# Column-sum pass on ScalarE gets two alternating scratch rows and a per-instruction semaphore; DMA addresses on the sync queue are computed ahead of their waits

A Trainium2 kernel in raw Bass, reviewed for correctness before it was run.

## The reference

~~~python
import numpy as np
import jax
import jax.numpy as jnp
def _softmax(x, axis=-1):
    return jax.nn.softmax(x, axis=axis)
def _gelu(x):
    return jax.nn.gelu(x, approximate=True)
def _silu(x):
    return jax.nn.silu(x)
def _sigmoid(x):
    return jax.nn.sigmoid(x)
def _layernorm(x, axis=-1, eps=1e-05):
    m = jnp.mean(x, axis=axis, keepdims=True)
    v = jnp.var(x, axis=axis, keepdims=True)
    return (x - m) / jnp.sqrt(v + eps)
def _scatter_add(tgt, idx, src, axis=0):
    return tgt.at[idx].add(src)
def _segment_sum(src, seg, n):
    return jax.ops.segment_sum(src, seg, n)
kernel_name = 'mk_adj_seq_d1_adj_r2_d5cb7f'
def setup_inputs(seed: int=0):
    np.random.seed(seed)
    _w = jnp.asarray
    def _rec_inputs():
        import jax
        import jax.numpy as jnp
        _gk = jax.random.key(seed)
        x = -0.0005207 + 1.001 * jax.random.normal(jax.random.fold_in(_gk, 1), (8192, 128), jnp.float32)
        _a = jax.random.bernoulli(jax.random.fold_in(_gk, 2), 0.000244141, (8192, 8192))
        _a = jnp.logical_or(_a, jnp.swapaxes(_a, -1, -2))
        _a = jnp.logical_or(_a, jnp.eye(8192, dtype=bool))
        _af = _a.astype(jnp.float32)
        _af = _af * jax.random.uniform(jax.random.fold_in(_gk, 3), (8192, 8192), jnp.float32, 0.05, 1)
        adj = _af
        return (x, adj)
    x, adj = _rec_inputs()
    def _L0_gnn_setup():
        import jax, jax.numpy as jnp
        import numpy as np
        N = 4096
        D = 128
        LN_EPS = 1e-05
        key = jax.random.key(seed)
        k1, k2, k3, k4 = jax.random.split(key, 4)
        inp = jax.random.normal(k1, (N, D), dtype=jnp.float32)
        adj = jax.random.uniform(k2, (N, N), dtype=jnp.float32)
        weight = jax.random.normal(k3, (D, D), dtype=jnp.float32) * (1.0 / np.sqrt(D))
        self_weight = jax.random.normal(k4, (D, D), dtype=jnp.float32) * (1.0 / np.sqrt(D))
        bias = jnp.zeros((D,), dtype=jnp.float32)
        ln_gamma = jnp.ones((D,), dtype=jnp.float32)
        ln_beta = jnp.zeros((D,), dtype=jnp.float32)
        return {'input': inp, 'adj': adj, 'weight': weight, 'self_weight': self_weight, 'bias': bias, 'ln_gamma': ln_gamma, 'ln_beta': ln_beta}
    _L0_gnn_all = _L0_gnn_setup()
    _L0_gnn_in = {k: v for k, v in _L0_gnn_all.items() if k in ('weight', 'self_weight', 'bias', 'ln_gamma', 'ln_beta')}
    del _L0_gnn_all
    return {'x': x, 'adj': adj, 'L0_gnn_weight': _L0_gnn_in['weight'], 'L0_gnn_self_weight': _L0_gnn_in['self_weight'], 'L0_gnn_bias': _L0_gnn_in['bias'], 'L0_gnn_ln_gamma': _L0_gnn_in['ln_gamma'], 'L0_gnn_ln_beta': _L0_gnn_in['ln_beta']}
def reference(x, adj, L0_gnn_weight, L0_gnn_self_weight, L0_gnn_bias, L0_gnn_ln_gamma, L0_gnn_ln_beta):
    import jax
    import jax.numpy as jnp
    def _L0_gnn_ref(input, adj, weight, self_weight, bias, ln_gamma, ln_beta):
        import jax, jax.numpy as jnp
        import numpy as np
        N = 4096
        D = 128
        LN_EPS = 1e-05
        deg = jnp.sum(adj, axis=0) + 1.0
        dinv = deg ** (-0.5)
        adj_ = dinv[:, None] * adj * dinv[None, :]
        support = input @ weight
        out = adj_ @ support + input @ self_weight + bias
        out = jax.nn.relu(out) + input
        mu = jnp.mean(out, axis=-1, keepdims=True)
        var = jnp.mean((out - mu) ** 2, axis=-1, keepdims=True)
        return (out - mu) * jax.lax.rsqrt(var + LN_EPS) * ln_gamma + ln_beta
    x = _L0_gnn_ref(x, adj, L0_gnn_weight, L0_gnn_self_weight, L0_gnn_bias, L0_gnn_ln_gamma, L0_gnn_ln_beta)
    return x
_drawn_inputs = setup_inputs
def setup_inputs(seed=0):
    import zlib
    import numpy as np
    out = dict(_drawn_inputs(seed))
    spreads = {'L0_gnn_bias': (0.0, 0.1), 'L0_gnn_ln_gamma': (1.0, 0.2), 'L0_gnn_ln_beta': (0.0, 0.1)}
    factors = {}
    for name, (base, spread) in spreads.items():
        noise = np.random.default_rng([zlib.crc32(name.encode()), seed]).standard_normal(out[name].shape)
        drawn = base * np.exp(spread * noise) if base else spread * noise
        out[name] = jnp.asarray(drawn.astype(out[name].dtype))
    for name, factor in factors.items():
        out[name] = (out[name] * factor).astype(out[name].dtype)
    return out
~~~

## The kernel before

This version failed with a data race:

~~~text
RaceCondition: Single-core race (core 0)
WRITE(junk) without proper synchronization with prior op WRITE(junk) which is Activation instruction #1, but this WRITE is only synchronized with Activation instructions through #0.
Prior Instruction I-1524 : ACT Activation wait:S[transposed]>=R[Activation_tmp_1521] out=[dt.bfloat16@junk_set:[[512, 128], [1, 512]], dt.float32@partial_set:[[64, 128], [1, 1]]] in=[dt.float32@store_set+7168:[[36864, 128], [1, 512]], 0, 1, 0] func=ActivationFunctionType.Copy 
Current Instruction I-1525 : ACT Activation out=[dt.bfloat16@junk_set:[[512, 128], [1, 512]], dt.float32@partial_set+16:[[64, 128], [1, 1]]] in=[dt.float32@store_set+16384:[[36864, 128], [1, 512]], 0, 1, 0] func=ActivationFunctionType.Copy 
~~~

~~~python
from contextlib import ExitStack, contextmanager
import concourse.bass as bass
from concourse import mybir
F32 = mybir.dt.float32
BF16 = mybir.dt.bfloat16
ALU = mybir.AluOpType
ACT = mybir.ActivationFunctionType
AX_X = mybir.AxisListType.X
P = 128
SQ = 32
QUARTERS = P // SQ
ROWS = 512
PLANES = 4
COLS = P * PLANES
SPARE = 2
STAGES = 4
KEPT = 4
EPS = 1e-5
@contextmanager
def steps(engine, start, end, step):
    with engine.Fori(0, (end - start) // step) as i:
        yield i * step + start
def gcn_kernel(nc, x, adj, weight, self_weight, bias, gamma, beta, out):
    N, D = x.shape
    assert D == P and N % COLS == 0 and ROWS == COLS
    BLOCKS = N // COLS
    H = N // ROWS
    CHUNKS = BLOCKS * H
    SETS = ROWS // SQ
    ADDED = H - KEPT
    LAST = BLOCKS - 1
    FIXED = H - SPARE
    AHEAD = H + SPARE
    assert H % STAGES == 0 and KEPT == STAGES and LAST % 2 == 1 and SPARE == 2 and FIXED > H - STAGES
    adj_view = adj.rearrange("(h s r) (k a c) -> k h a r s c", s=SETS, r=SQ, a=QUARTERS, c=COLS // QUARTERS)
    x_view = x.rearrange("(k p b) d -> k p (b d)", p=P, b=PLANES)
    out_view = out.rearrange("(k p b) d -> k p (b d)", p=P, b=PLANES)
    with ExitStack() as ctx:
        def sb(name, shape, dt=F32):
            return ctx.enter_context(nc.sbuf_tensor(name, shape, dt))
        def sem(name):
            return ctx.enter_context(nc.semaphore(name))
        store = sb("store", [P, PLANES, (H + SPARE) * ROWS])
        staging = sb("staging", [P, STAGES, SETS * P])
        agg = sb("agg", [P, ADDED, ROWS])
        xs = sb("xs", [P, 2, PLANES, D])
        partial = sb("partial", [P, PLANES, H])
        degree = sb("degree", [P, PLANES])
        minus_half = sb("minus_half", [P, PLANES])
        dinv = sb("dinv", [P, BLOCKS, PLANES])
        junk = sb("junk", [P, ROWS], BF16)
        spare = staging[:, :, :].rearrange("p s f -> p (s f)")
        used = [0]
        def carve(n):
            used[0] += n
            assert used[0] <= STAGES * SETS * P
            return spare[:, used[0] - n:used[0]]
        def planes(ap):
            return ap.rearrange("p (b d) -> p b d", b=PLANES)
        w_sb, ws_sb, ident = carve(D), carve(D), carve(P)
        bias_sb, gamma_sb, beta_sb = carve(D), carve(D), carve(D)
        x_row = [planes(carve(COLS)) for _ in range(4)]
        x_t = [planes(carve(COLS)) for _ in range(2)]
        agg_f = [carve(ROWS) for _ in range(4)]
        pre = [planes(carve(COLS)) for _ in range(2)]
        res = [planes(carve(COLS)) for _ in range(2)]
        stats = [carve(6 * PLANES).rearrange("p (b s) -> p b s", b=PLANES) for _ in range(2)]
        mean_var = [carve(2 * PLANES).rearrange("p (b s) -> p b s", b=PLANES) for _ in range(2)]
        var_eps = [carve(PLANES) for _ in range(2)]
        rstd = [carve(PLANES) for _ in range(2)]
        shift = [carve(PLANES) for _ in range(2)]
        bank = [ctx.enter_context(nc.psum_tensor(f"bank{i}", [P, ROWS], F32)) for i in range(8)]
        kept = bank[:KEPT]
        product = bank[KEPT:]
        xt_ps, self_ps, aggw_ps = bank[0], bank[1], bank[2]
        staged = [sem(f"staged{i}") for i in range(STAGES)]
        x_loaded = [sem(f"x_loaded{i}") for i in range(2)]
        transposed = sem("transposed")
        summed = sem("summed")
        degree_ready = sem("degree_ready")
        reduced = sem("reduced")
        dinv_ready = sem("dinv_ready")
        scaled = sem("scaled")
        multiplied = sem("multiplied")
        added = sem("added")
        half_set = sem("half_set")
        const_loaded = sem("const_loaded")
        ident_zero = sem("ident_zero")
        ident_ready = sem("ident_ready")
        xf_loaded = [sem(f"xf_loaded{i}") for i in range(4)]
        agg_done = sem("agg_done")
        xt_done = sem("xt_done")
        xt_copied = sem("xt_copied")
        self_done = sem("self_done")
        aggw_done = sem("aggw_done")
        self_read = sem("self_read")
        pre_done = sem("pre_done")
        relu_done = sem("relu_done")
        stats_done = sem("stats_done")
        mv_done = sem("mv_done")
        var_done = sem("var_done")
        rstd_done = sem("rstd_done")
        shift_done = sem("shift_done")
        normed = sem("normed")
        gained = sem("gained")
        finished = sem("finished")
        stored = [sem(f"stored{i}") for i in range(2)]
        def row_chunk(t):
            return (t + FIXED) % H if isinstance(t, int) else t - SPARE
        def place(h, par):
            return h + SPARE * par if isinstance(h, int) and h >= FIXED else h
        block = ctx.enter_context(nc.Block())
        @block.sync
        def _(sp):
            def load(k, h, u, leaves=None):
                start = h * (ROWS * N) + k * COLS
                if leaves is not None:
                    start = sp.snap(start)
                    sp.wait_ge(transposed, leaves)
                for a in range(QUARTERS):
                    first = adj_view[0, 0, a]
                    src = bass.AP(tensor=first.tensor, offset=first.offset + start, ap=first.ap)
                    dst = staging[SQ * a:SQ * a + SQ, u, :].rearrange("p (s c) -> p s c", s=SETS)
                    sp.dma_start(dst, src).then_inc(staged[u], 16)
            def block_loads(k, first=False):
                for u in range(STAGES):
                    load(k, row_chunk(u), u, leaves=None if first else k * H + (u + 1 - STAGES))
                with steps(sp, STAGES, H, STAGES) as t:
                    for u in range(STAGES):
                        load(k, row_chunk(t + u), u, leaves=k * H + t + (u + 1 - STAGES))
            block_loads(0, first=True)
            with steps(sp, 1, BLOCKS, 1) as k:
                block_loads(k)
            with steps(sp, 0, H, 2) as f:
                for u in range(2):
                    sp.wait_ge(finished, f + (u + 1))
                    sp.dma_start(out_view[bass.ds(f + u, 1)].rearrange("k p c -> (k p) c"),
                                 res[u][:, :, :].rearrange("p b d -> p (b d)")).then_inc(stored[u], 16)
            for u in range(2):
                sp.wait_ge(stored[u], 16 * (H // 2))
        @block.gpsimd
        def _(pool):
            def x_block(k, par, first=False):
                if not first:
                    pool.wait_ge(multiplied, (k - 1) * H)
                pool.dma_start(xs[:, par].rearrange("p b d -> p (b d)"),
                               x_view[bass.ds(k, 1)].rearrange("k p c -> (k p) c")).then_inc(x_loaded[par], 16)
            def power(k):
                pool.wait_ge(degree_ready, k + 1)
                nc.gpsimd.tensor_tensor(dinv[:, bass.ds(k, 1), :].rearrange("p k b -> p (k b)"), degree[:, :],
                                        minus_half[:, :], ALU.pow).then_inc(dinv_ready, 1)
            nc.gpsimd.memset(minus_half[:, :], -0.5).then_inc(half_set, 1)
            x_block(0, 0, first=True)
            x_block(1, 1, first=True)
            nc.gpsimd.memset(agg[:, :, :], 0.0).then_inc(added, ADDED)
            pool.wait_ge(half_set, 1)
            power(0)
            power(1)
            with steps(pool, 2, BLOCKS, 2) as k:
                for par in range(2):
                    x_block(k + par, par)
                    power(k + par)
            pool.wait_ge(transposed, CHUNKS)
            for dst, src in ((w_sb, weight[:, :]), (ws_sb, self_weight[:, :]),
                             (bias_sb, bias.partition_broadcast(P)), (gamma_sb, gamma.partition_broadcast(P)),
                             (beta_sb, beta.partition_broadcast(P))):
                pool.dma_start(dst, src).then_inc(const_loaded, 16)
            for f in range(4):
                pool.dma_start(x_row[f].rearrange("p b d -> p (b d)"), x_view[f]).then_inc(xf_loaded[f], 16)
            nc.gpsimd.memset(ident, 0.0).then_inc(ident_zero, 1)
            pool.wait_ge(ident_zero, 1)
            nc.gpsimd.affine_select(out=ident, in_=ident, compare_op=ALU.not_equal, fill=1.0, base=0,
                                    pattern=[[-1, P]], channel_multiplier=1).then_inc(ident_ready, 1)
            pool.wait_ge(const_loaded, 5 * 16)
            beta_b = beta_sb.unsqueeze(1).to_broadcast([P, PLANES, D])
            def finish(f, u, load):
                v = u % 2
                pool.wait_ge(var_done, f + 1)
                nc.gpsimd.tensor_tensor(rstd[v], var_eps[v], minus_half[:, :], ALU.pow).then_inc(rstd_done, 1)
                pool.wait_ge(gained, f + 1)
                nc.gpsimd.tensor_tensor(res[v], res[v], beta_b, ALU.add).then_inc(finished, 1)
                if load:
                    pool.dma_start(x_row[u].rearrange("p b d -> p (b d)"),
                                   x_view[bass.ds(f + 4, 1)].rearrange("k p c -> (k p) c")).then_inc(xf_loaded[u], 16)
            with steps(pool, 0, H - 4, 4) as f:
                for u in range(4):
                    finish(f + u, u, True)
            for u in range(4):
                finish(H - 4 + u, u, False)
        @block.tensor
        def _(pe):
            def chunk(k, h, u, par, first=False, bank_free=None):
                dst = product[u] if bank_free else kept[u]
                if bank_free == "added":
                    pe.wait_ge(added, (k + 1) * ADDED + (h - KEPT - STAGES + 1))
                if bank_free == "collected":
                    pe.wait_ge(agg_done, h - STAGES + 1)
                rows = bass.ds(place(h, par) * ROWS, ROWS)
                for b in range(PLANES):
                    mm = nc.tensor.matmul(dst[:, :], xs[:, par, b, :], store[:, b, rows],
                                          start=(b == 0 and bool(bank_free or first)), stop=(b == PLANES - 1),
                                          skip_group_check=not bank_free)
                mm.then_inc(multiplied, 1)
            def column_block(k, par, first=False):
                pe.wait_ge(scaled, k + 1)
                for u in range(KEPT):
                    chunk(k, u, u, par, first=first)
                with steps(pe, KEPT, H - STAGES, STAGES) as h:
                    for u in range(STAGES):
                        chunk(k, h + u, u, par, bank_free="added")
                for u in range(STAGES):
                    chunk(k, H - STAGES + u, u, par, bank_free="added")
            column_block(0, 0, first=True)
            with steps(pe, 1, LAST, 2) as k:
                column_block(k, 1)
                column_block(k + 1, 0)
            def turn_x(f, u):
                pe.wait_ge(xf_loaded[u], 16 * (f // 4) + 16)
                for b in range(PLANES):
                    mm = nc.tensor.transpose(xt_ps[:, b * P:b * P + P], x_row[u][:, b, :], ident)
                mm.then_inc(xt_done, 1)
            def dense_terms(f, u):
                v = u % 2
                pe.wait_ge(xt_copied, f + 1)
                if not (isinstance(f, int) and f == 0):
                    pe.wait_ge(self_read, f)
                for b in range(PLANES):
                    mm = nc.tensor.matmul(self_ps[:, b * D:b * D + D], x_t[v][:, b, :], ws_sb, start=True, stop=True)
                mm.then_inc(self_done, 1)
                pe.wait_ge(agg_done, f + 1)
                if not (isinstance(f, int) and f == 0):
                    pe.wait_ge(pre_done, f)
                rows = agg_f[u].rearrange("p (m b) -> p b m", b=PLANES)
                for b in range(PLANES):
                    mm = nc.tensor.matmul(aggw_ps[:, b * D:b * D + D], rows[:, b, :], w_sb, start=True, stop=True)
                mm.then_inc(aggw_done, 1)
            pe.wait_ge(scaled, BLOCKS)
            for u in range(KEPT):
                chunk(LAST, u, u, 1)
            pe.wait_ge(const_loaded, 5 * 16)
            pe.wait_ge(ident_ready, 1)
            pe.wait_ge(agg_done, KEPT)
            for u in range(4):
                turn_x(u, u)
                chunk(LAST, KEPT + u, u, 1, bank_free="added")
                dense_terms(u, u)
            with steps(pe, 4, H - KEPT - 4, 4) as f:
                for u in range(4):
                    turn_x(f + u, u)
                    chunk(LAST, f + (KEPT + u), u, 1, bank_free="collected")
                    dense_terms(f + u, u)
            for u in range(4):
                f = H - KEPT - 4 + u
                turn_x(f, u)
                chunk(LAST, f + KEPT, u, 1, bank_free="collected")
                dense_terms(f, u)
            for u in range(4):
                turn_x(H - 4 + u, u)
                dense_terms(H - 4 + u, u)
        @block.scalar
        def _(act):
            def sum_chunk(k, t, par):
                act.wait_ge(transposed, k * H + t + 1)
                rows = bass.ds(place(row_chunk(t), par) * ROWS, ROWS)
                for b in range(PLANES):
                    last = nc.scalar.activation(junk[:, :], store[:, b, rows], ACT.Copy,
                                                accum_out=partial[:, b, bass.ds(t, 1)])
                last.then_inc(summed, 1)
            with steps(act, 0, BLOCKS, 2) as k:
                for par in range(2):
                    act.wait_ge(degree_ready, k + par)
                    for u in range(STAGES):
                        sum_chunk(k + par, u, par)
                    with steps(act, STAGES, H, STAGES) as t:
                        for u in range(STAGES):
                            sum_chunk(k + par, t + u, par)
            def copy_xt(f, u):
                act.wait_ge(xt_done, f + 1)
                nc.scalar.activation(x_t[u % 2], xt_ps[:, :].rearrange("p (b m) -> p b m", b=PLANES),
                                     ACT.Copy).then_inc(xt_copied, 1)
            def normalise(f, u):
                v = u % 2
                act.wait_ge(shift_done, f + 1)
                if not (isinstance(f, int) and f < 2):
                    act.wait_ge(stored[v], 16 * (f // 2))
                for b in range(PLANES):
                    last = nc.scalar.activation(res[v][:, b, :], pre[v][:, b, :], ACT.Identity,
                                                scale=rstd[v][:, b:b + 1], bias=shift[v][:, b:b + 1])
                last.then_inc(normed, 1)
            copy_xt(0, 0)
            for f in range(2):
                copy_xt(f + 1, f + 1)
                normalise(f, f)
            with steps(act, 2, H - 2, 2) as f:
                for u in range(2):
                    copy_xt(f + (u + 1), u + 1)
                    normalise(f + u, u)
            copy_xt(H - 1, 1)
            normalise(H - 2, 0)
            normalise(H - 1, 1)
        @block.vector
        def _(dve):
            def transpose(k, t, par):
                u = t % STAGES
                dve.wait_ge(staged[u], (k * (H // STAGES) + t // STAGES + 1) * (16 * QUARTERS))
                at = place(row_chunk(t), par) * ROWS
                dst = store[:, :, at:at + ROWS].rearrange("p b (s r) -> p s b r", r=SQ)
                src = staging[:, u, :].rearrange("p (s c b) -> p s b c", s=SETS, b=PLANES)
                nc.vector.transpose(dst, src).then_inc(transposed, 1)
            def scale_block(k, par):
                dve.wait_ge(summed, k * H + H)
                if not (isinstance(k, int) and k == 0):
                    dve.wait_ge(dinv_ready, k)
                nc.vector.tensor_reduce(degree[:, :], partial[:, :, :], AX_X, ALU.add).then_inc(reduced, 1)
                dve.wait_ge(reduced, k + 1)
                nc.vector.tensor_scalar(degree[:, :], degree[:, :], 1.0, None, ALU.add).then_inc(degree_ready, 1)
                dve.wait_ge(x_loaded[par], (k // 2) * 16 + 16)
                dve.wait_ge(dinv_ready, k + 1)
                d = dinv[:, bass.ds(k, 1), :].rearrange("p k b -> p (k b)").unsqueeze(2).to_broadcast([P, PLANES, D])
                nc.vector.tensor_tensor(xs[:, par], xs[:, par], d, ALU.mult).then_inc(scaled, 1)
            def add(k, h, u):
                dve.wait_ge(multiplied, k * H + h + 1)
                dve.wait_ge(added, k * ADDED + (h - KEPT + 1))
                a = agg[:, bass.ds(h - KEPT, 1), :].rearrange("p h r -> p (h r)")
                nc.vector.tensor_tensor(a, a, product[u][:, :], ALU.add).then_inc(added, 1)
            def refill(k, h, par):
                dve.wait_ge(multiplied, k * H + h + 1)
                t = h + AHEAD - H
                if t < H:
                    transpose(k + 1, t, 1 - par)
                else:
                    transpose(k + 2, t - H, par)
            def column_block(k, par, last=False):
                for h in range(H):
                    if h >= KEPT:
                        add(k, h, h % STAGES)
                    if h == FIXED:
                        scale_block(k + 1, 1 - par)
                    if not (last and h >= FIXED):
                        refill(k, h, par)
            for t in range(H):
                transpose(0, t, 0)
            for t in range(SPARE):
                transpose(1, t, 1)
            scale_block(0, 0)
            with steps(dve, 0, LAST - 1, 2) as k:
                column_block(k, 0)
                column_block(k + 1, 1)
            column_block(LAST - 1, 0, last=True)
            bias_b = bias_sb.unsqueeze(1).to_broadcast([P, PLANES, D])
            gamma_b = gamma_sb.unsqueeze(1).to_broadcast([P, PLANES, D])
            def collect(h, u):
                dve.wait_ge(multiplied, LAST * H + h + 1)
                if isinstance(h, int) and h < KEPT:
                    nc.vector.tensor_copy(agg_f[u], kept[u][:, :]).then_inc(agg_done, 1)
                    return
                dve.wait_ge(aggw_done, h - 4 + 1)
                a = agg[:, bass.ds(h - KEPT, 1), :].rearrange("p h r -> p (h r)")
                nc.vector.tensor_tensor(agg_f[u], a, product[u][:, :], ALU.add).then_inc(agg_done, 1)
            def pre_norm(f, u):
                v = u % 2
                if not (isinstance(f, int) and f < 2):
                    dve.wait_ge(normed, f - 1)
                dve.wait_ge(self_done, f + 1)
                nc.vector.tensor_tensor(pre[v], planes(self_ps[:, :]), bias_b, ALU.add).then_inc(self_read, 1)
                dve.wait_ge(self_read, f + 1)
                dve.wait_ge(aggw_done, f + 1)
                for b in range(PLANES):
                    scale = dinv[:, bass.ds(f, 1), b:b + 1].rearrange("p k b -> p (k b)")
                    last = nc.vector.scalar_tensor_tensor(pre[v][:, b, :], aggw_ps[:, b * D:b * D + D], scale,
                                                          pre[v][:, b, :], ALU.mult, ALU.add)
                last.then_inc(pre_done, 1)
            def moments(f, u, more):
                v = u % 2
                dve.wait_ge(pre_done, f + 1)
                nc.vector.scalar_tensor_tensor(pre[v].rearrange("p b d -> p (b d)"),
                                               pre[v].rearrange("p b d -> p (b d)"), 0.0,
                                               x_row[u].rearrange("p b d -> p (b d)"),
                                               ALU.max, ALU.add).then_inc(relu_done, 1)
                dve.wait_ge(relu_done, f + 1)
                for b in range(PLANES):
                    last = nc.vector.bn_stats(stats[v][:, b, :], pre[v][:, b, :])
                last.then_inc(stats_done, 1)
                dve.wait_ge(stats_done, f + 1)
                if more:
                    collect(f + KEPT, u)
                for b in range(PLANES):
                    last = nc.vector.bn_aggr(mean_var[v][:, b, :], stats[v][:, b, :])
                last.then_inc(mv_done, 1)
                dve.wait_ge(mv_done, f + 1)
                nc.vector.tensor_scalar(var_eps[v], mean_var[v][:, :, 1], EPS, None, ALU.add).then_inc(var_done, 1)
            def shift_of(f, u):
                v = u % 2
                dve.wait_ge(rstd_done, f + 1)
                nc.vector.scalar_tensor_tensor(shift[v], mean_var[v][:, :, 0], -1.0, rstd[v],
                                               ALU.mult, ALU.mult).then_inc(shift_done, 1)
            def gain(f, u):
                dve.wait_ge(normed, f + 1)
                nc.vector.tensor_tensor(res[u % 2], res[u % 2], gamma_b, ALU.mult).then_inc(gained, 1)
            def output(f, u, more=True):
                pre_norm(f, u)
                moments(f, u, more)
                if not (isinstance(f, int) and f == 0):
                    gain(f - 1, (u - 1) % 2)
                shift_of(f, u)
            for h in range(KEPT):
                collect(h, h)
            dve.wait_ge(const_loaded, 5 * 16)
            for f in range(4):
                output(f, f)
            with steps(dve, 4, H - KEPT, 4) as f:
                for u in range(4):
                    output(f + u, u)
            for u in range(4):
                output(H - 4 + u, u, more=False)
            gain(H - 1, 1)
_INS = ["x", "adj", "L0_gnn_weight", "L0_gnn_self_weight", "L0_gnn_bias", "L0_gnn_ln_gamma", "L0_gnn_ln_beta"]
_OUTS = [((8192, 128), "float32")]
def kernel(**inputs):
    import numpy as _np
    import concourse.bacc as _bacc
    from concourse import mybir as _mybir
    from concourse.bass_utils import run_bass_kernel_spmd as _run
    nc = _bacc.Bacc("TRN2", target_bir_lowering=False, num_devices=1)
    arrays, args = {}, []
    for name in _INS:
        a = _np.ascontiguousarray(inputs[name])
        arrays[f"in_{name}_dram"] = a
        args.append(nc.dram_tensor(f"in_{name}_dram", a.shape, _mybir.dt.from_np(a.dtype), kind="ExternalInput").ap())
    for i, (shape, dtype) in enumerate(_OUTS):
        dt = _mybir.dt.from_np(_np.dtype(dtype))
        args.append(nc.dram_tensor(f"out_{i}_dram", shape, dt, kind="ExternalOutput").ap())
    gcn_kernel(nc, *args)
    r = _run(nc, [arrays], core_ids=[0])
    return r.results[0]["out_0_dram"]
~~~

## The change

The ScalarE column sums write their unwanted elementwise result to a scratch tile. That tile now has two halves, and each activation waits on `summed` until the earlier user of its half has completed. `summed` therefore counts activations instead of chunks, the block loop is peeled so that the very first activations need no wait, and VectorE's wait is rescaled to match. On the sync queue the source and destination offsets are put into registers before the semaphore wait, so that each DMA can be issued as soon as its wait is met.

~~~diff
--- before.py
+++ after.py
@@ -19,8 +19,10 @@
 @contextmanager
 def steps(engine, start, end, step):
     with engine.Fori(0, (end - start) // step) as i:
         yield i * step + start
+def moved(ap, by):
+    return bass.AP(tensor=ap.tensor, offset=ap.offset + by, ap=ap.ap)
 def gcn_kernel(nc, x, adj, weight, self_weight, bias, gamma, beta, out):
     N, D = x.shape
     assert D == P and N % COLS == 0 and ROWS == COLS
     BLOCKS = N // COLS
@@ -47,9 +49,9 @@
         partial = sb("partial", [P, PLANES, H])
         degree = sb("degree", [P, PLANES])
         minus_half = sb("minus_half", [P, PLANES])
         dinv = sb("dinv", [P, BLOCKS, PLANES])
-        junk = sb("junk", [P, ROWS], BF16)
+        junk = sb("junk", [P, 2, ROWS], BF16)
         spare = staging[:, :, :].rearrange("p s f -> p (s f)")
         used = [0]
         def carve(n):
             used[0] += n
@@ -115,12 +117,12 @@
             def load(k, h, u, leaves=None):
                 start = h * (ROWS * N) + k * COLS
                 if leaves is not None:
                     start = sp.snap(start)
+                    sp.lower_val(start * 4)
                     sp.wait_ge(transposed, leaves)
                 for a in range(QUARTERS):
-                    first = adj_view[0, 0, a]
-                    src = bass.AP(tensor=first.tensor, offset=first.offset + start, ap=first.ap)
+                    src = moved(adj_view[0, 0, a], start)
                     dst = staging[SQ * a:SQ * a + SQ, u, :].rearrange("p (s c) -> p s c", s=SETS)
                     sp.dma_start(dst, src).then_inc(staged[u], 16)
             def block_loads(k, first=False):
                 for u in range(STAGES):
@@ -132,10 +134,11 @@
             with steps(sp, 1, BLOCKS, 1) as k:
                 block_loads(k)
             with steps(sp, 0, H, 2) as f:
                 for u in range(2):
+                    rows = sp.snap((f + u) * (ROWS * D))
                     sp.wait_ge(finished, f + (u + 1))
-                    sp.dma_start(out_view[bass.ds(f + u, 1)].rearrange("k p c -> (k p) c"),
+                    sp.dma_start(moved(out_view[0], rows),
                                  res[u][:, :, :].rearrange("p b d -> p (b d)")).then_inc(stored[u], 16)
             for u in range(2):
                 sp.wait_ge(stored[u], 16 * (H // 2))
         @block.gpsimd
@@ -258,23 +261,29 @@
                 turn_x(H - 4 + u, u)
                 dense_terms(H - 4 + u, u)
         @block.scalar
         def _(act):
-            def sum_chunk(k, t, par):
+            def sum_chunk(k, t, par, first=False):
                 act.wait_ge(transposed, k * H + t + 1)
                 rows = bass.ds(place(row_chunk(t), par) * ROWS, ROWS)
                 for b in range(PLANES):
-                    last = nc.scalar.activation(junk[:, :], store[:, b, rows], ACT.Copy,
-                                                accum_out=partial[:, b, bass.ds(t, 1)])
-                last.then_inc(summed, 1)
-            with steps(act, 0, BLOCKS, 2) as k:
-                for par in range(2):
-                    act.wait_ge(degree_ready, k + par)
+                    if not (first and b < 2):
+                        act.wait_ge(summed, (k * H + t) * PLANES + (b - 1))
+                    nc.scalar.activation(junk[:, b % 2, :], store[:, b, rows], ACT.Copy,
+                                         accum_out=partial[:, b, bass.ds(t, 1)]).then_inc(summed, 1)
+            def sum_block(k, par, first=False):
+                if not first:
+                    act.wait_ge(degree_ready, k)
+                for u in range(STAGES):
+                    sum_chunk(k, u, par, first=first and u == 0)
+                with steps(act, STAGES, H, STAGES) as t:
                     for u in range(STAGES):
-                        sum_chunk(k + par, u, par)
-                    with steps(act, STAGES, H, STAGES) as t:
-                        for u in range(STAGES):
-                            sum_chunk(k + par, t + u, par)
+                        sum_chunk(k, t + u, par)
+            sum_block(0, 0, first=True)
+            with steps(act, 1, LAST, 2) as k:
+                sum_block(k, 1)
+                sum_block(k + 1, 0)
+            sum_block(LAST, 1)
             def copy_xt(f, u):
                 act.wait_ge(xt_done, f + 1)
                 nc.scalar.activation(x_t[u % 2], xt_ps[:, :].rearrange("p (b m) -> p b m", b=PLANES),
                                      ACT.Copy).then_inc(xt_copied, 1)
@@ -307,9 +316,9 @@
                 dst = store[:, :, at:at + ROWS].rearrange("p b (s r) -> p s b r", r=SQ)
                 src = staging[:, u, :].rearrange("p (s c b) -> p s b c", s=SETS, b=PLANES)
                 nc.vector.transpose(dst, src).then_inc(transposed, 1)
             def scale_block(k, par):
-                dve.wait_ge(summed, k * H + H)
+                dve.wait_ge(summed, (k + 1) * (H * PLANES))
                 if not (isinstance(k, int) and k == 0):
                     dve.wait_ge(dinv_ready, k)
                 nc.vector.tensor_reduce(degree[:, :], partial[:, :, :], AX_X, ALU.add).then_inc(reduced, 1)
                 dve.wait_ge(reduced, k + 1)
~~~

## The check

The check is the build for the chip, then a run in the instruction-level simulator with its race detector on. The run must end, and the outputs must be finite and agree with the reference within bounds. The ways it can end:

A. it passes
B. a data race: two accesses to the same memory (SBUF, PSUM or DRAM) that nothing orders, a PSUM bank conflict among them
C. a semaphore race: a wait that different increments can meet, or an increment or clear that is not ordered with a wait and can change what the wait sees
D. deadlock or hang: instructions wait on each other for ever, whether the build finds the cycle, the simulator stops, or the run times out
E. NaN or inf turns up in an output or on the way
F. wrong values: finite, but they differ from the reference by more than the check allows
G. a read of memory that was never written or still holds another tile's data, or an access out of bounds
H. the build refuses the kernel: no space, an operand or instruction that the hardware rules do not allow, or a check of the builder such as low-precision accumulation
I. the chip stops the program with an error

## The review, before the run

With N = 8192: BLOCKS = H = 16, ADDED = 12, LAST = 15, FIXED = 14, CHUNKS = 256.

**`junk`, the buffer that raced.** Number the activations n = (k·16 + t)·4 + b. Each writes `junk[:, b % 2, :]`, so the previous writer of that half is n−2. The wait `(k * H + t) * PLANES + (b - 1)` equals n−1, which is reached when activations 0..n−2 are complete. The skip `first and b < 2` drops only n = 0 and n = 1, which have no predecessor. Chunk u = 1 starts at n = 4 and waits for 3. ScalarE alone increments `summed`, in order, so no other increment can meet the wait.

**Loop peeling.** `steps(act, 1, LAST, 2)` gives 7 trips, k = 1, 3, ..., 13, covering blocks 1..14. Blocks 0 and 15 stand outside. Parity is k % 2 throughout, matching `transpose`. `degree_ready >= k` still guards reuse of `partial` after the reduction of block k−1.

**`summed` at VectorE.** `(k + 1) * (H * PLANES)` is 64 per block and 1024 at the end, matching 64 increments per block. The existing `staged` wait already reaches 4096, so the size is not new.

**`store`.** Refill at h writes the slot of chunk (k, h) after `multiplied >= k*H + h + 1`. That chunk follows `scaled`, which follows all of `summed`, so ScalarE's reads are covered too. Spare slots 14..17 alternate by `par`. Transposes total 16 + 2 + 14·16 + 14 = 256.

**`staging`.** Load n waits for `transposed >= n - 3`, so the user n−4 has left. Four DMAs raise `staged[u]` by 64, and the next four are issued only after that transpose.

**`agg`, `product`, `kept`.** The memset gives 12. Add (k, h) waits for 12k + h − 3, and PE waits for 12(k+1) + h − 7. For k = 1, h = 4 that is 21, exactly add (0, 12) on the same bank. The final `collect` has no wait on `added`, but PE chunks 4..7 waited for 189..192 and VectorE waits on their `multiplied`. `kept` accumulates in banks 0–3, which are reused only after `agg_done >= 4`.

**`xs`, `degree`, `dinv`.** The reload waits for block k−2's matmuls. `dinv_ready >= k` protects `degree`, and `reduced` orders the in-place add.

**Tail.** `xt_ps` is freed by `xt_copied` in the preceding `dense_terms`, `self_ps` by `self_read`, and `aggw_ps` by `pre_done`. `pre`, `shift`, `rstd` and `mean_var` are reused after `normed >= f - 1`, and `res` after `stored`. `x_row` is reloaded after `gained`, which follows both readers. `gain(f-1)` precedes `shift_of(f)`, so GpSimd's `finish(f-1)` can complete; no wait cycle was found.

**Carving.** 8024 of 8192 words are used, and constants load only after `transposed >= 256`.

**Addresses.** `moved(out_view[0], rows)` steps 65536 elements per chunk, one `[128, 512]` block. The adjacency source is the former expression put in a helper.

**Space.** Bytes per partition: 147456 + 32768 + 24576 + 4096 + 256 + 16 + 16 + 256 + 2048 = 211488. The Trainium skill's SBUF page gives about 208 KiB usable on trn2, which is 212992. The added 1 KiB fits with about 1.5 KB to spare.

**Numerics.** Sums, products and statistics are fp32; only the discarded elementwise copy is bf16. Column index k·512 + 4p + b agrees among the transposed adjacency, `x_view`, `dinv` and the output. The mean/variance path is the reference's formula.

**Least trust.** `sp.lower_val(start * 4)` is a new builder call whose result is dropped, and SBUF is nearly full; either could only stop the build. After that comes the long tail, which no earlier run reached under the race detector and which relies on transitive ordering.

A 0.75, B 0.08, C 0.03, D 0.02, E 0.01, F 0.02, G 0.01, H 0.07, I 0.01

Forecast: A

## The result

The version passed the check.

## Why

**The race that stopped the earlier version.** The message names two activations that both write `junk`. The first reads `store_set+7168`, which is 14·512: slot 14, plane 0, the chunk at t = 0 of a `par` 0 block. The second reads +16384 = 7168 + 18·512, the same chunk at plane 1. Nothing ordered the one write after the other: only the last activation of a chunk raised `summed`, and ScalarE did not wait on it.

In the new version activation n = (k·16 + t)·4 + b writes `junk[:, b % 2, :]`. Its wait, `(k * H + t) * PLANES + (b - 1)`, equals n − 1, which is met when activations 0 to n − 2 are complete. The previous writer of that half is n − 2. The skipped waits, `first and b < 2`, are n = 0 and n = 1, and these have no predecessor on their half. The check ran with the race detector on and reported nothing here. Had the wait been one lower, n − 2 would have been left unordered, which is a race of the reported kind, between activations two apart (not run).

**The consumer's count.** Every activation now raises `summed`, so a block gives 64 instead of 16. VectorE's wait became `(k + 1) * (H * PLANES)`. With the old `k * H + H`, the first reduction could have started after 16 activations, or four chunks, while most columns of `partial` were unwritten (not run).

**Reuse of `partial`.** `act.wait_ge(degree_ready, k)` holds block k until block k − 1 has been reduced. The peeled loop has seven trips, k = 1, 3, ..., 13, for blocks 1 to 14. Blocks 0 and 15 stand outside with parities 0 and 1, the parities that `transpose` uses. Without the peeling, the loop body would have needed a wait of −1 for n = 0, or the same skip on every trip (not run).

**Addresses.** `moved(adj_view[0, 0, a], start)` is the earlier expression in a helper. `moved(out_view[0], rows)` steps ROWS·D = 65536 elements, one [128, 512] block of rows, because ROWS equals COLS. A step of ROWS alone would have made the stores overlap (not run).

**Space.** The tensors add up to 211488 bytes per partition, against about 212992 by the Trainium skill's SBUF page. Four rows of `junk`, one per plane, would have come to 213536 and crossed that figure (not run).

**The tail.** The earlier report is about the first chunk of a column sum, and no earlier run is shown past it. The final `collect` has no wait on `added`, but PE's chunks 4 to 7 of the last block wait for 189 to 192, and VectorE waits on their `multiplied`. `xt_ps`, `self_ps` and `aggw_ps` are handed back through `xt_copied`, `self_read` and `pre_done`. The pass confirms that these chains suffice in the simulator.

**Not settled.** No run isolates `junk` from the address changes, so nothing shows whether the new `sp.snap` of the store offset ahead of its wait or `sp.lower_val(start * 4)` had any effect. How near the outputs came to the error bound is not shown either.

## On a chip

Speed and real engine timing are open, as nothing shown ran on a chip. By the skill's PSUM page, two engines on one bank and quadrant at once raise an error on hardware; the code keeps them apart with semaphores, which the simulator accepted. The accuracy of `ALU.pow` on GpSimd on silicon rests on nothing shown.

## The review in hindsight

The forecast was right. The step that decided it was numbering the activations and comparing the wait, n − 1, with the previous user of the same half, n − 2, then checking that the skip drops only n = 0 and n = 1. The second was following the rescaled `summed` to its other waiter and finding 64 per block on both sides.

The review did not use the offsets in the race message, 7168 and 16384, which show that the collision was between two consecutive planes of one chunk. It also did not say why `b % 2` alternates across chunks: PLANES is even, so `b % 2` equals n % 2.

Its doubt about `sp.lower_val` could not be closed from the printed code, and it kept a share on H for that. Several tail buffers were closed by naming a semaphore, without the index arithmetic that `junk` and `agg` received; those lines hold, but they were asserted more than worked out.

## What to carry to other kernels

When one engine other than TensorE writes the same scratch bytes in consecutive instructions, even discarded results need ordering: the earlier version failed on exactly such a write. With m rotating buffers, number the instructions and check that instruction n waits until n − m is complete. When a semaphore's increments change from per group to per instruction, rescale every other wait on it, and recount the SBUF budget when scratch is duplicated.
